# Two-layer perceiver: cross-attention, self-attention, expert and ternary feed-forward layers

A Trainium2 kernel in Tile, and a series of changes to it. Each change is traced through the code, then its result is given.

The kernel keeps eight [128, 512] tiles `g.x` resident in SBUF and takes them through five stages, from `l0_xattn` to `l1_ffn`. In `l1_layer` each step covers one batch and two pairs of heads, one pair to each of its two `p` tiles: `scores` fills `mm` banks by matmul, `copy_predicated` masks them into `p`, and the softmax runs on VectorE and ScalarE. The probabilities of the step before are transposed by `transpose_keys` through `tp` banks into `pT` and `pT_tail` tiles, and `attend` accumulates 13 key blocks into the `acc` bank `po`. Weights stream through the three-slot pool `weights`, while `l1_ffn` rounds four weight units per matrix to ternary values. Tile derives the semaphores from tile accesses, and a tile that finds no free slot waits until the last access of an earlier tile of its tag.

## The inputs

The reference program's inputs, by name, type and shape:

~~~text
x: float32 [16, 64, 512]
ctx_1024: float32 [16, 1601, 512]
mask_Bx1xSxS2_bk1: bool [16, 1, 64, 1601]
L0_xattn_w_sim: float32 [1536]
L0_xattn_b_sim: float32 [1]
L0_xattn_W_qv: float32 [2048, 512]
L0_xattn_b_qv: float32 [512]
L0_attn_Wq: float32 [512, 512]
L0_attn_bq: float32 [512]
L0_attn_Wk: float32 [512, 512]
L0_attn_bk: float32 [512]
L0_attn_Wv: float32 [512, 512]
L0_attn_bv: float32 [512]
L0_attn_Wo: float32 [512, 512]
L0_attn_bo: float32 [512]
L0_ffn_router_w: float32 [512, 8]
L0_ffn_router_b: float32 [8]
L0_ffn_routed_w1: float32 [8, 512, 256]
L0_ffn_routed_w3: float32 [8, 512, 256]
L0_ffn_routed_w2: float32 [8, 256, 512]
L0_ffn_shared_w1: float32 [2, 512, 256]
L0_ffn_shared_w3: float32 [2, 512, 256]
L0_ffn_shared_w2: float32 [2, 256, 512]
L1_xattn_Wq: float32 [512, 512]
L1_xattn_bq: float32 [512]
L1_xattn_Wk: float32 [512, 512]
L1_xattn_bk: float32 [512]
L1_xattn_Wv: float32 [512, 512]
L1_xattn_bv: float32 [512]
L1_xattn_Wo: float32 [512, 512]
L1_xattn_bo: float32 [512]
L1_attn_Wq: float32 [512, 512]
L1_attn_Wk: float32 [512, 512]
L1_attn_Wv: float32 [512, 512]
L1_attn_lq1: float32 [16]
L1_attn_lq2: float32 [16]
L1_attn_lk1: float32 [16]
L1_attn_lk2: float32 [16]
L1_attn_Wo: float32 [512, 512]
L1_attn_bo: float32 [512]
L1_attn_ln1_g: float32 [512]
L1_attn_ln1_b: float32 [512]
L1_attn_ln2_g: float32 [512]
L1_attn_ln2_b: float32 [512]
L1_attn_W1: float32 [2048, 512]
L1_attn_b1: float32 [2048]
L1_attn_W2: float32 [512, 2048]
L1_attn_b2: float32 [512]
L1_ffn_w1: float32 [2048, 512]
L1_ffn_conv_w: float32 [2048, 1, 3]
L1_ffn_conv_b: float32 [2048]
L1_ffn_w2: float32 [512, 2048]
~~~

## The kernel

This version passes the check below. Parts that the changes do not touch are left out, as marked.

~~~python
import math
from contextlib import ExitStack
import concourse.bass as bass
import concourse.tile as tile
from concourse import mybir
from concourse.bass import ds, ts
from concourse.masks import make_identity
from concourse._compat import with_exitstack
F32 = mybir.dt.float32
U8 = mybir.dt.uint8
BF16 = mybir.dt.bfloat16
AF = mybir.ActivationFunctionType
ALU = mybir.AluOpType
AX = mybir.AxisListType
PSUM = bass.MemoryType.PSUM
P = 128
B, S, D, S2 = 16, 64, 512, 1601
NT = B * S // P
NH = 2
TH = NT // NH
NC = D // P
KT = [(k * P, min(P, S2 - k * P)) for k in range((S2 + P - 1) // P)]
KN = [(n * 512, min(512, S2 - n * 512)) for n in range((S2 + 511) // 512)]
NEXP, NSH, FFE = 8, 2, 256
FF = 2048
NF = FF // P
HX, HDX = 16, 32
HA, DA = 16, 16
LAMBDA_INIT = 0.8 - 0.6 * math.exp(-0.3)
EPS = 1e-5
FMAX = 3.4028234663852886e38
MAGIC = 12582912.0
_COLS = {}
# ... lines 34 to 41 left out
NCOLS = _n
_ROWS = {n: i for i, n in enumerate(("b_qv", "a0_bv", "a0_bo", "x1_bo", "a1_bo", "a1_b2"))}
NMISC = 8 + 1 + 4 * DA
class Ctx:
    pass
def load_unit(g, src, pool=None):
    w = (pool or g.wpool).tile([P, NC, 512], F32, tag="w", name="w")
    g.nc.sync.dma_start(out=w, in_=src.rearrange("(c p) n -> p c n", p=P))
    return w
def load_row(g, pool, name):
    r = pool.tile([P, D], F32, tag="row_" + name, name="row_" + name, bufs=1)
    i = _ROWS[name]
    g.nc.sync.dma_start(out=r, in_=g.rows[i : i + 1, :].to_broadcast([P, D]))
    return r
def col(g, name, i):
    at, n = _COLS[name]
    return g.cols[:, at + i : at + i + 1]
def mm(g, tag="mm"):
    return g.ps.tile([P, 512], F32, tag=tag, name="ps_" + tag, bufs=g.psbufs[tag])
def evac(g, out, in_):
    g.turn ^= 1
    if g.turn:
        g.nc.scalar.copy(out, in_)
    else:
        g.nc.vector.tensor_copy(out, in_)
def rstd_of(g, pool, var, n):
    nc = g.nc
    r = pool.tile([P, n], F32, tag=f"ln_rstd{n}", name="ln_rstd")
    nc.vector.tensor_scalar(r, var, EPS, 2.0**-20, ALU.add, ALU.mult)
    nc.scalar.activation(r, r, AF.Sqrt)
    nc.vector.reciprocal(r, r)
    nc.vector.tensor_scalar(r, r, 2.0**-10, None, ALU.mult)
    return r
def ln_stats(g, pool, tiles):
    nc = g.nc
    n = len(tiles)
    mv = pool.tile([P, n, 2], F32, tag=f"ln_mv{n}", name="ln_mv")
    for i, t in enumerate(tiles):
        st = pool.tile([P, 6], F32, tag="ln_st", name="ln_st")
        nc.vector.bn_stats(st, t)
        nc.vector.bn_aggr(mv[:, i, :], st)
    return mv, rstd_of(g, pool, mv[:, :, 1], n)
def ln_apply(g, out, in_, stats, i):
    mv, r = stats
    g.nc.vector.tensor_scalar(
        out, in_, mv[:, i, 0:1], r[:, i : i + 1], ALU.subtract, ALU.mult
    )
def transpose4(g, src):
    pt = mm(g, tag="tp").rearrange("p (c x) -> p c x", c=NC)
    for c in range(NC):
        g.nc.tensor.transpose(pt[:, c, :], src[:, ts(c, P)], g.ident)
    return pt
def norm_half(g, small, upool, tpool, h, keep=False):
    stats = ln_stats(g, small, [g.x[t] for t in range(h * TH, (h + 1) * TH)])
    uT = tpool.tile([P, NC, 512], F32, tag="uT", name="uT")
    us = []
    for i in range(TH):
        u = upool.tile([P, D], F32, tag="u", name="u")
        ln_apply(g, u, g.x[h * TH + i], stats, i)
        evac(g, uT[:, :, ts(i, P)], transpose4(g, u))
        us.append(u)
    return us, uT
def mm_k(g, out, lhs, rhs, n=NC):
    for c in range(n):
        g.nc.tensor.matmul(out, lhsT=lhs(c), rhs=rhs(c), start=(c == 0), stop=(c == n - 1))
def softmax_rows(g, small, p):
    nc = g.nc
    negm = small.tile([P, 1], F32, tag="negm", name="negm")
    nc.vector.tensor_reduce(negm, p, AX.X, ALU.max, negate=True)
    rs = small.tile([P, 1], F32, tag="rs", name="rs")
    nc.scalar.activation(p, p, AF.Exp, bias=negm, accum_out=rs)
    nc.vector.reciprocal(rs, rs)
    return negm, rs
def load_ctx_T(g, pool, b, n):
    k0, w = KN[n]
    tag = "ctxT" if w == 512 else "ctxT_tail"
    t = pool.tile([P, NC, w], F32, tag=tag, name=tag, bufs=None if w == 512 else 2)
    g.nc.sync.dma_start(
        out=t, in_=g.ctx_T[b, :, k0 : k0 + w].rearrange("(c p) k -> p c k", p=P)
    )
    return t
def transpose_keys(g, pool, p, ns=None):
    out = []
    for n in range(len(KN)) if ns is None else ns:
        k0, w = KN[n]
        pt = mm(g, tag="tp").rearrange("p (c x) -> p c x", c=4)
        blocks = (w + P - 1) // P
        tag = "pT" if blocks > 1 else "pT_tail"
        pT = pool.tile([P, blocks, P], F32, tag=tag, name="pT", bufs=None if blocks > 1 else 2)
        for j in range(blocks):
            kw = min(P, w - j * P)
            g.nc.tensor.transpose(pt[:kw, j, :], p[:, k0 + j * P : k0 + j * P + kw], g.ident)
            out.append(pT[:kw, j, :])
        kw = min(P, w)
        evac(g, pT[:kw, :blocks, :], pt[:kw, :blocks, :])
    return out
def residual(g, small, t, ps, row):
    tmp = small.tile([P, D], F32, tag="res", name="res")
    g.nc.vector.tensor_tensor(tmp, ps, row, ALU.add)
    g.nc.gpsimd.tensor_tensor(g.x[t], g.x[t], tmp, ALU.add)
def l0_xattn(g, d):
    nc, tc = g.nc, g.tc
    with ExitStack() as es:
        pool = lambda n, k, **kw: es.enter_context(tc.tile_pool(name=n, bufs=k, **kw))
        one = pool("x0_one", 1)
        small = pool("x0_small", 4)
        upool = pool("x0_u", TH + 2)
        tpool = pool("x0_t", 2)
        kpool = pool("x0_k", 6)
        ppool = pool("x0_p", 2)
        ptpool = pool("x0_pt", 4)
        fpool = pool("x0_f", 2)
        spool = pool("x0_s", 1)
        brow = load_row(g, one, "b_qv")
        bsim = g.misc[:, 8:9]
        wqv = []
        same = one.tile([P, P], F32, tag="same", name="same")
        nc.gpsimd.memset(same, 0.0)
        nc.gpsimd.memset(same[0:S, 0:S], 1.0)
        nc.gpsimd.memset(same[S:P, S:P], 1.0)
        for h in range(NH):
            enc, encT = norm_half(g, small, upool, tpool, h)
            if not wqv:
                wqv = [load_unit(g, d["W_qv"][ts(k, 512), :], own) for k, own in enumerate((None,) * 3 + (one,))]
            encW = one.tile([P, NC, 512], F32, tag="encW", name="encW")
            for c in range(NC):
                nc.vector.tensor_scalar(
# ... lines 169 to 171 left out
            hqT = tpool.tile([P, NC, 512], F32, tag="hqT", name="hqT", bufs=1)
            mcol = small.tile([P, TH], F32, tag="mcol", name="mcol")
            def similarity(i):
                t = h * TH + i
                p = ppool.tile([P, S2], F32, tag="p", name="p")
                for n, (k0, w) in enumerate(KN):
                    ps = mm(g)
                    cT = [load_ctx_T(g, kpool, 2 * t + j, n) for j in range(2)]
                    for c in range(NC):
                        for j in range(2):
# ... lines 182 to 185 left out
                            )
                    nc.scalar.copy(p[:, k0 : k0 + w], ps[:, :w])
                psc = mm(g, tag="acc")
                mm_k(
# ... lines 190 to 196 left out
                )
                return p, rs
            def attended(i, p, rs):
                t = h * TH + i
                pT = transpose_keys(g, ptpool, p)
                po = mm(g, tag="acc")
                for n, (k0, w) in enumerate(KN):
                    kb = (w + P - 1) // P
                    kw = min(P, w)
                    tag = "ctxT" if w == 512 else "ctx_tail"
                    cks = []
                    for j in range(2):
                        ck = kpool.tile(
                            [P, kb, D], F32, tag=tag, name="ck", bufs=None if w == 512 else 2
                        )
                        nc.sync.dma_start(
                            out=ck[:kw],
                            in_=g.ctx[2 * t + j, k0 : k0 + w, :].rearrange(
                                "(k p) d -> p k d", p=kw
                            ),
                        )
                        cks.append(ck)
                    for k in range(kb):
                        kk = n * 4 + k
                        for j in range(2):
                            nc.tensor.matmul(
                                po[ts(j, S), :], lhsT=pT[kk][:, ts(j, S)], rhs=cks[j][:kw, k, :],
                                start=(kk == 0), stop=(kk == len(KT) - 1),
                            )
                hq = fpool.tile([P, D], F32, tag="hq", name="hq")
# ... lines 227 to 229 left out
            for i in range(TH):
                now = similarity(i)
                if before is not None:
                    attended(i - 1, *before)
                before = now
# ... lines 235 to 237 left out
            bt = small.tile([TH, 2, S], F32, tag="bt", name="bt")
            pbv = pb[:TH, :P].rearrange("p (j s) -> p j s", j=2)
            bm = small.tile([TH, 2], F32, tag="bm", name="bm")
# ... lines 241 to 252 left out
            bcol = small.tile([P, TH], F32, tag="bcol", name="bcol")
            nc.vector.tensor_copy(bcol, pb2[:, :TH])
            for i in range(TH):
                t = h * TH + i
                eT, qT = encT[:, :, ts(i, P)], hqT[:, :, ts(i, P)]
                f2 = fpool.tile([P, NC, P], F32, tag="f2", name="f2")
                nc.gpsimd.tensor_tensor(f2, eT, qT, ALU.mult)
                bsel = fpool.tile([P, P], F32, tag="bsel", name="bsel")
# ... lines 261 to 266 left out
                f3 = fpool.tile([P, NC, P], F32, tag="f3", name="f3")
# ... lines 268 to 277 left out
def l0_attn(g, d):
    nc, tc = g.nc, g.tc
    with ExitStack() as es:
        pool = lambda n, k, **kw: es.enter_context(tc.tile_pool(name=n, bufs=k, **kw))
# ... lines 282 to 286 left out
        spool = pool("a0_s", 3)
        wq, wk, wv = (load_unit(g, d["a0_W" + n]) for n in "qkv")
        wo = load_unit(g, d["a0_Wo"], one)
        bv, bo = load_row(g, one, "a0_bv"), load_row(g, one, "a0_bo")
        causal = one.tile([P, P], F32, tag="causal", name="causal")
# ... lines 292 to 297 left out
        for h in range(NH):
            _, uT = norm_half(g, small, upool, tpool, h)
            qT = tpool.tile([P, NC, 512], F32, tag="qT", name="qT")
            kT = tpool.tile([P, NC, 512], F32, tag="kT", name="kT")
# ... lines 302 to 311 left out
            for i in range(TH):
                ps = mm(g)
                mm_k(g, ps, lambda c: uT[:, c, ts(i, P)], lambda c: wv[:, c, :])
                v = vpool.tile([P, D], F32, tag="v", name="v")
                nc.vector.tensor_tensor(v, ps, bv, ALU.add)
                vs.append(v)
            ps_, os_ = [], []
            for i in range(TH):
# ... lines 320 to 325 left out
                p = spool.tile([P, P], F32, tag="p", name="p", bufs=TH + 1)
                nc.vector.tensor_tensor(p, ps[:, :P], causal, ALU.add)
                ps_.append((p, softmax_rows(g, small, p)[1]))
            for i, (p, rs) in enumerate(ps_):
                pt = mm(g, tag="tp")
                nc.tensor.transpose(pt[:, :P], p, g.ident)
                pT = spool.tile([P, P], F32, tag="pT", name="pT")
                nc.scalar.copy(pT, pt[:, :P])
                po = mm(g, tag="acc")
                nc.tensor.matmul(po, lhsT=pT, rhs=vs[i], start=True, stop=True)
                o = spool.tile([P, D], F32, tag="o", name="o", bufs=TH)
                nc.scalar.activation(o, po, AF.Copy, scale=rs)
                os_.append(o)
            for i, o in enumerate(os_):
                oT = spool.tile([P, NC, P], F32, tag="oT", name="oT")
# ... lines 341 to 344 left out
def l0_ffn(g, d):
# ... lines 346 to 348 left out
    with ExitStack() as es:
        pool = lambda n, k, **kw: es.enter_context(tc.tile_pool(name=n, bufs=k, **kw))
# ... lines 351 to 356 left out
        rw = one.tile([P, NC, NEXP], F32, tag="rw", name="rw")
        nc.sync.dma_start(out=rw, in_=d["router_w"])
        before = one.tile([P, NEXP, NEXP], F32, tag="before", name="before")
# ... lines 360 to 364 left out
        for h in range(NH):
            _, uT = norm_half(g, small, upool, tpool, h)
            uTs.append(uT)
            ps = mm(g, tag="tp")
            pl = ps[:, : TH * NEXP].rearrange("p (t e) -> p t e", t=TH)
            for i in range(TH):
                mm_k(g, pl[:, i, :], lambda c: uT[:, c, ts(i, P)], lambda c: rw[:, c, :])
            lg = small.tile(E4, F32, tag="lg", name="lg")
# ... lines 373 to 375 left out
            cnt = small.tile(E4, F32, tag="cnt", name="cnt")
            for i in range(TH):
                a = lg[:, i, :].unsqueeze(1).to_broadcast([P, NEXP, NEXP])
                b = lg[:, i, :].unsqueeze(2).to_broadcast([P, NEXP, NEXP])
                gt = small.tile([P, NEXP, NEXP], F32, tag="gt", name="gt")
                eq = small.tile([P, NEXP, NEXP], F32, tag="eq", name="eq")
# ... lines 382 to 387 left out
            m = small.tile([P, TH], F32, tag="m", name="m")
# ... lines 389 to 391 left out
            gate = small.tile(E4, F32, tag="gate", name="gate")
# ... lines 393 to 395 left out
            nc.vector.tensor_tensor(gate, gate, m.unsqueeze(2).to_broadcast(E4), ALU.mult)
            gates.append(gate)
        for e in range(NEXP + NSH):
            w13 = g.wpool.tile([P, 2, NC, FFE], F32, tag="w", name="w13")
# ... lines 400 to 403 left out
            w2 = w2pool.tile([P, FFE // P, D], F32, tag="w2", name="w2")
            nc.sync.dma_start(out=w2, in_=d["e_w2"][e].rearrange("(c p) n -> p c n", p=P))
            for h in range(NH):
                hT = spool.tile([P, FFE // P, 512], F32, tag="hT", name="hT")
                for f in range(FFE // P):
# ... lines 409 to 412 left out
                    si = spool.tile([P, 512], F32, tag="si", name="si")
                    nc.scalar.activation(si, ps1, AF.Silu)
                    nc.vector.tensor_tensor(hT[:, f, :], si, ps3, ALU.mult)
                for i in range(TH):
# ... lines 417 to 422 left out
                    if e < NEXP:
                        nc.vector.scalar_tensor_tensor(
                            g.x[t], po, gates[h][:, i, e : e + 1], g.x[t], ALU.mult, ALU.add
                        )
                    else:
                        nc.vector.tensor_tensor(g.x[t], po, g.x[t], ALU.add)
KC = [(0, 384), (384, 384), (768, 384), (1152, 449)]
def l1_layer(g, d):
    nc, tc = g.nc, g.tc
    wk, wv = g.wk, g.wv
    NP = HX // 2
    with ExitStack() as es:
        pool = lambda n, k, **kw: es.enter_context(tc.tile_pool(name=n, bufs=k, **kw))
        one = pool("l1_one", 1)
        small = pool("l1_small", 2)
        cpool = pool("x1_c", 3)
        kpool = pool("x1_k", 6)
        vpool = pool("x1_v", 16)
        mpool = pool("x1_m", 1)
        ppool = pool("x1_p", 4)
        ptpool = pool("x1_pt", 6)
        spool = pool("x1_s", 1)
        apool = pool("a1_s", 1)
        prod = pool("a1_prod", 2)
        x1bo = load_row(g, one, "x1_bo")
        a1bo, b2 = load_row(g, one, "a1_bo"), load_row(g, one, "a1_b2")
        parity = one.tile([P, 2], F32, tag="parity", name="parity")
        nc.gpsimd.memset(parity, 0.0)
        for r in range(4):
            nc.gpsimd.memset(parity[ts(r, HDX), r % 2 : r % 2 + 1], float(HDX) ** -0.5)
        spread = one.tile([NP, 2, NC, P], F32, tag="spread", name="spread")
        nc.gpsimd.memset(spread, 0.0)
        for j in range(2):
            for pl in range(2):
                nc.gpsimd.memset(spread[:, j, :, ds((2 * pl + j) * HDX, HDX)], 1.0)
            nc.gpsimd.affine_select(
                out=spread[:, j], in_=spread[:, j], compare_op=ALU.is_equal, fill=0.0,
                base=0, pattern=[[-2, NC], [-1, 2], [0, 2 * HDX]], channel_multiplier=1,
            )
        lam = one.tile([P, 2], F32, tag="lam", name="lam")
        lq = g.misc[:, 9 : 9 + 4 * DA].rearrange("p (k q d) -> p k q d", k=2, q=2)
        lprod = one.tile([P, 2, DA], F32, tag="lprod", name="lprod")
# ... lines 465 to 470 left out
        zero = one.tile([P, 1], F32, tag="zero", name="zero")
        nc.gpsimd.memset(zero, 0.0)
        ctxs, kTs, vs = {}, {}, {}
        def load_ctx(b):
            for n, (k0, w) in enumerate(KC):
                tag = "ctxT" if n < 3 else "ctxT_last"
                t = cpool.tile([P, NC, w], F32, tag=tag, name=tag, bufs=None if n < 3 else 1)
                nc.sync.dma_start(
                    out=t, in_=g.ctx_T[b, :, k0 : k0 + w].rearrange("(c p) k -> p c k", p=P)
                )
                ctxs[b, n] = t
        def project_k(b, f, n):
            w = KC[n][1]
            ps = mm(g)
            mm_k(g, ps[:, :w], lambda c: wk[:, c, ts(f, P)], lambda c: ctxs[b, n][:, c, :])
            tag = "kT" if n < 3 else "kT_last"
            kT = kpool.tile([P, w], F32, tag=tag, name=tag, bufs=None if n < 3 else 2)
            nc.scalar.activation(kT, ps[:, :w], AF.Identity, bias=col(g, "x1_bk", f))
            kTs[b, f, n] = kT
        def project_v(b, half, n):
            k0, w = KC[n]
            for k in range((w + P - 1) // P):
                kw = min(P, w - k * P)
# ... lines 494 to 499 left out
                v = vpool.tile([P, 256], F32, tag="v", name="v")
                evac(g, v[:kw], ps[:kw, :256])
                vs[b, half, k0 // P + k] = v[:kw]
        def queries(t):
            u = apool.tile([P, D], F32, tag="z", name="u")
            ln_apply(g, u, g.x[t], ln_stats(g, small, [g.x[t]]), 0)
            uT = apool.tile([P, NC, P], F32, tag="hT", name="uT", bufs=2)
            evac(g, uT, transpose4(g, u))
            wq = load_unit(g, d["x1_Wq"])
            ps = mm(g).rearrange("p (f x) -> p f x", f=NC)
            for f in range(NC):
                mm_k(g, ps[:, f, :], lambda c: wq[:, c, ts(f, P)], lambda c: uT[:, c, :])
            qT = spool.tile([P, NC, P], F32, tag="qT", name="qT", bufs=2)
            at, n = _COLS["x1_bq"]
            nc.vector.tensor_tensor(
                qT, ps, g.cols[:, at : at + n].unsqueeze(2).to_broadcast([P, NC, P]), ALU.add
            )
            return qT
        def prepare(b, qT):
            mk = mpool.tile([P, S2], U8, tag="mk", name="mk")
            for j in range(2):
                nc.sync.dma_start(out=mk[ts(j, S), :], in_=g.mask[b])
            nc.vector.tensor_scalar(mk, mk, 0.0, None, ALU.is_equal)
            qbd = spool.tile([P, NC, 2, S], F32, tag="qbd", name="qbd", bufs=2)
            for j in range(2):
                nc.vector.tensor_scalar(
                    qbd[:, :, j, :], qT[:, :, ts(b % 2, S)], parity[:, j : j + 1], None, ALU.mult
                )
            return mk, qbd
        def scores(b, f, ns, ps_, mk, qbd):
            banks = [(n, j, mm(g)) for n in ns for j in range(2)]
            for n, j, bank in reversed(banks):
                nc.tensor.matmul(
                    bank[:, : KC[n][1]],
                    lhsT=qbd[ts(j, 2 * HDX), f].rearrange("p j s -> p (j s)"),
                    rhs=kTs[b, f, n][ts(j, 2 * HDX), :],
                    start=True, stop=True,
                )
            for n, j, bank in banks:
                k0, w = KC[n]
                nc.vector.copy_predicated(
                    ps_[j][:, k0 : k0 + w], mk[:, k0 : k0 + w], bank[:, :w]
                )
        def attend(b, f, pTs, po):
            for k in reversed(range(len(KT))):
                for j in (1, 0):
                    nc.tensor.matmul(
                        po[ts(j, 2 * HDX), ts(f, P)],
                        lhsT=vs[b, f // 2, k][:, ts(2 * (f % 2) + j, 2 * HDX)], rhs=pTs[j][k],
                        start=(k == len(KT) - 1), stop=(k == 0),
                    )
        otile = {}
        def finish(b, po, rs8):
            t, hb = divmod(b, 2)
            pt = mm(g, tag="tp")
            nc.tensor.transpose(pt[:NP, :P], rs8, g.ident)
            rsT = small.tile([NP, P], F32, tag="rsT", name="rsT")
            nc.vector.tensor_copy(rsT, pt[:NP, :P])
            pr = mm(g, tag="tp")
            for f in range(NC):
                for j in range(2):
                    nc.tensor.matmul(
                        pr[:, ts(f, S)], lhsT=spread[:, j, f, :], rhs=rsT[:, ts(j, S)],
                        start=(j == 0), stop=(j == 1),
                    )
            rb = spool.tile([P, NC, S], F32, tag="rb", name="rb")
            nc.scalar.copy(rb.rearrange("p f s -> p (f s)"), pr[:, : NC * S])
            if hb == 0:
                otile[t] = spool.tile([P, NC, P], F32, tag="oT", name="oT")
            oT = otile[t]
            pv = po.rearrange("p (f j s) -> p f j s", f=NC, j=2)
            for r in range(4):
                rows = ts(r, HDX)
                nc.vector.tensor_tensor(
                    oT[rows, :, ts(hb, S)], pv[rows, :, r % 2, :], rb[rows], ALU.mult
                )
            if hb == 0:
                return
            wo = load_unit(g, d["x1_Wo"])
            at, n = _COLS["x1_bv"]
            nc.vector.tensor_tensor(
                oT, oT, g.cols[:, at : at + n].unsqueeze(2).to_broadcast([P, NC, P]), ALU.add
            )
            py = mm(g, tag="acc")
            mm_k(g, py, lambda c: oT[:, c, :], lambda c: wo[:, c, :])
            residual(g, spool, t, py, x1bo)
            otile.pop(t)
        CH = 2
        def products(q, k, out, n, split):
            kv = k.rearrange("p (j d) -> p j d", d=16).unsqueeze(1).to_broadcast([P, CH, 32, 16])
            for i in range(n // CH):
                pr = prod.tile([P, CH, 32, 16], F32, tag="prod", name="prod")
                qv = q[:, ts(i, CH), :]
                eng = nc.gpsimd if i % split == split - 1 else nc.vector
                eng.tensor_tensor(pr, qv.unsqueeze(2).to_broadcast([P, CH, 32, 16]), kv, ALU.mult)
                nc.vector.tensor_reduce(
                    out[:, ts(i, CH * 32)], pr.rearrange("p i j d -> p (i j) d"), AX.X, ALU.add
                )
                if i % 4 == 3:
                    yield
        def norm_T(src, gname, bname):
            z = apool.tile([P, D], F32, tag="z", name="z")
            ln_apply(g, z, src, ln_stats(g, small, [src]), 0)
            pt = transpose4(g, z)
            dst = apool.tile([P, NC, P], F32, tag="hT", name="hT", bufs=2)
            for c in range(NC):
                nc.scalar.activation(
                    dst[:, c, :], pt[:, c, :], AF.Identity,
                    scale=col(g, gname, c), bias=col(g, bname, c),
                )
            return dst
        def later(t):
            u = apool.tile([P, D], F32, tag="u", name="u")
# ... lines 613 to 615 left out
            for n, s in (("q", float(DA) ** -0.5), ("k", 1.0), ("v", 1.0)):
                w = load_unit(g, d["a1_W" + n])
                ps = mm(g)
                mm_k(g, ps, lambda c: hT[:, c, :], lambda c: w[:, c, :])
                o = apool.tile([P, D], F32, tag="qkv" + n, name="qkv")
                nc.scalar.activation(o, ps, AF.Copy, scale=s)
                qkv.append(o)
            q, k, v = qkv
            yield
            att = apool.tile([P, 32, 32], F32, tag="att", name="att")
            raw = att.rearrange("p i j -> p (i j)")
            yield from products(q.rearrange("p (i d) -> p i d", d=16), k, raw, 32, 3)
            nan = apool.tile([P, 32 * 32], U8, tag="nan", name="nan")
# ... lines 629 to 631 left out
            m = small.tile([P, 32], F32, tag="am", name="am")
# ... lines 633 to 649 left out
            o = apool.tile([P, D], F32, tag="qkvq", name="o")
            yield from products(a2, v, o, HA, 2)
            o3 = o.rearrange("p (a d) -> p a d", a=HA)
            big = small.tile([P, HA], F32, tag="big", name="big")
            nc.vector.tensor_reduce(big, o3, AX.X, ALU.max, apply_absolute_value=True)
            nc.vector.tensor_scalar(big, big, 1.0, None, ALU.max)
            inv = small.tile([P, HA], F32, tag="inv", name="inv")
            nc.vector.reciprocal(inv, big)
            nc.vector.tensor_tensor(o3, o3, inv.unsqueeze(2).to_broadcast([P, HA, 32]), ALU.mult)
            sq = apool.tile([P, D], F32, tag="z", name="sq")
            nc.scalar.activation(sq, o, AF.Square)
            r = small.tile([P, HA], F32, tag="rms", name="rms")
# ... lines 662 to 672 left out
            oT = apool.tile([P, NC, P], F32, tag="hT", name="oT", bufs=2)
            evac(g, oT, transpose4(g, o))
            wo = load_unit(g, d["a1_Wo"])
            py = mm(g)
            mm_k(g, py, lambda c: oT[:, c, :], lambda c: wo[:, c, :])
# ... lines 678 to 684 left out
            for k in range(4):
                w = load_unit(g, d["W1T"][:, ts(k, 512)])
                ps = mm(g).rearrange("p (f x) -> p f x", f=4)
                hid = apool.tile([P, 4, P], F32, tag="hid", name="hid", bufs=2)
                for f in range(4):
# ... lines 690 to 692 left out
                    )
                w = load_unit(g, d["W2T"][ts(k, 512), :])
                for f in range(4):
                    nc.tensor.matmul(
# ... lines 697 to 703 left out
        qT = queries(0)
        for n in range(len(KC)):
            project_k(0, 0, n)
        pending = None
        behind = iter(())
        for b in range(B):
            if b % 2 == 0 and b > 0:
                qT = qT_next
            mk, qbd = prepare(b, qT)
            for f in range(NC):
                bk, fk = divmod(b * NC + f + 1, NC)
                ahead = (lambda n: project_k(bk, fk, n)) if bk < B else (lambda n: None)
                ps_ = []
                for j in range(2):
                    p = ppool.tile([P, S2], F32, tag="p", name="p")
                    nc.gpsimd.memset(p, -1e15)
                    ps_.append(p)
                scores(b, f, (0, 1), ps_, mk, qbd)
                if pending is not None:
                    first = transpose_keys(g, ptpool, pending[2][0], (0, 1))
                scores(b, f, (2, 3), ps_, mk, qbd)
                rs = [softmax_rows(g, small, p)[1] for p in ps_]
                if pending is not None:
                    pTs = [
                        first + transpose_keys(g, ptpool, pending[2][0], (2, 3)),
                        transpose_keys(g, ptpool, pending[2][1]),
                    ]
                    attend(*pending[:2], pTs, pending[3])
                    if f == 0:
                        finish(b - 1, *pending[3:])
                if f == 0:
                    po = mm(g, tag="acc")
                    rs8 = small.tile([P, NP], F32, tag="rs8", name="rs8")
                for j in range(2):
                    nc.vector.tensor_copy(rs8[:, 2 * f + j : 2 * f + j + 1], rs[j])
                for n in range(len(KC)):
                    ahead(n)
                    if f % 2 == 0:
                        project_v(b, f // 2, n)
                if f == 2 and b + 1 < B:
                    load_ctx(b + 1)
                if b % 2 == 1 and f == 1 and b + 1 < B:
                    qT_next = queries(b // 2 + 1)
                pending = (b, f, ps_, po, rs8)
                if b % 2 == 0 and b > 0 and f == 0:
                    behind = later(b // 2 - 1)
                for _ in range(2):
                    next(behind, None)
            for _ in behind if b % 2 == 1 else ():
                pass
        pTs = [transpose_keys(g, ptpool, p) for p in pending[2]]
        attend(*pending[:2], pTs, pending[3])
        finish(B - 1, *pending[3:])
        for _ in later(NT - 1):
            pass
def l1_ffn(g, d, out):
    nc, tc = g.nc, g.tc
    with ExitStack() as es:
        pool = lambda n, k, **kw: es.enter_context(tc.tile_pool(name=n, bufs=k, **kw))
        one = pool("f1_one", 1)
        small = pool("f1_small", 4)
        upool = pool("f1_u", 3)
        tpool = pool("f1_t", 2)
        spool = pool("f1_s", 3)
        hpool = pool("f1_h", 1)
        wpool = pool("f1_w", 1)
        def load(name, k):
            src = d[name][:, ts(k, 512)] if name == "w1T" else d[name][ts(k, 512), :]
            return load_unit(g, src, None if k < 3 else wpool)
        def ternary(name):
            ws = [load(name, k) for k in range(4)]
            part = small.tile([P, 4], F32, tag="wpart", name="wpart")
            for k, w in enumerate(ws):
                nc.vector.tensor_reduce(
                    part[:, k : k + 1], w, AX.XY, ALU.add, apply_absolute_value=True
                )
            ps = mm(g, tag="tp")
            nc.tensor.matmul(ps[:, :4], lhsT=g.ones, rhs=part, start=True, stop=True)
            inv = one.tile([P, 1], F32, tag="inv" + name, name="inv")
            nc.vector.tensor_reduce(inv, ps[:, :4], AX.X, ALU.add)
            nc.vector.tensor_scalar(inv, inv, 1.0 / (D * FF), EPS, ALU.mult, ALU.max)
            sc = one.tile([P, 1], F32, tag="sc" + name, name="sc")
            nc.vector.reciprocal(sc, inv)
            out = []
            for k, w in enumerate(ws):
                wb = one.tile([P, NC, 512], BF16, tag=f"b{name}{k}", name="wb")
                nc.vector.tensor_scalar(w, w, sc, 1.0, ALU.mult, ALU.min)
                nc.vector.tensor_scalar(w, w, -1.0, MAGIC, ALU.max, ALU.add)
                nc.vector.tensor_scalar(wb, w, MAGIC, None, ALU.subtract)
                out.append(wb)
            return out, inv
        def across(row):
            pb = mm(g, tag="tp")
            for i in range(TH):
                dg = spool.tile([P, P], F32, tag="dg", name="dg")
                nc.vector.tensor_scalar(dg, g.ident, row[:, i : i + 1], None, ALU.mult)
                nc.tensor.matmul(pb[:, ts(i, P)], lhsT=g.ones, rhs=dg, start=True, stop=True)
            return pb
        def scale_of(amax, n, tag):
            sc = small.tile([P, n], F32, tag=tag, name=tag)
            inv = small.tile([P, n], F32, tag=tag + "i", name=tag + "i")
            nc.vector.tensor_scalar(sc, amax, EPS, None, ALU.max)
            nc.vector.reciprocal(sc, sc)
            nc.vector.tensor_scalar(sc, sc, 127.0, None, ALU.mult)
            nc.vector.reciprocal(inv, sc)
            return sc, inv
        identb = one.tile([P, P], BF16, tag="identb", name="identb")
        nc.vector.tensor_copy(identb, g.ident)
        w1, inv1 = ternary("w1T")
        w2, inv2 = ternary("w2T")
        for h in range(NH):
            stats = ln_stats(g, small, [g.x[h * TH + i] for i in range(TH)])
            uT = tpool.tile([P, NC, 512], BF16, tag="uT", name="uT")
            amax = small.tile([P, TH], F32, tag="amax1", name="amax1")
            us = []
            for i in range(TH):
                u = upool.tile([P, D], F32, tag="u", name="u", bufs=TH + 1)
# ... lines 821 to 823 left out
                )
                us.append(u)
            sc, inv = scale_of(amax, TH, "sc1")
            for i in range(TH):
                nc.vector.tensor_scalar(us[i], us[i], sc[:, i : i + 1], MAGIC, ALU.mult, ALU.add)
                q = upool.tile([P, D], BF16, tag="q", name="q")
                nc.vector.tensor_scalar(q, us[i], MAGIC, None, ALU.subtract)
                pt = g.ps.tile([P, NC, P], BF16, tag="tp", name="ps_tq", bufs=g.psbufs["tp"])
# ... lines 832 to 835 left out
            invb = spool.tile([P, 512], F32, tag="invb", name="invb", bufs=2)
            nc.scalar.copy(invb, across(inv))
            sT = hpool.tile([P, NF, 512], F32, tag="sT", name="sT")
            big = hpool.tile([P, 4, 512], F32, tag="big", name="big")
            nb = 512 // S
            for f in range(NF):
# ... lines 842 to 847 left out
                hs = spool.tile([P, nb, S], F32, tag="hs", name="hs")
                nc.vector.tensor_tensor(hs.rearrange("p b s -> p (b s)"), ps, invb, ALU.mult)
                y = spool.tile([P, nb, S], F32, tag="y", name="y")
# ... lines 851 to 867 left out
            top = spool.tile([P, 512], F32, tag="top", name="top", bufs=1)
            nc.vector.tensor_reduce(top, big.rearrange("p f t -> p t f"), AX.X, ALU.max)
            amax = small.tile([P, TH], F32, tag="amax2", name="amax2")
# ... lines 871 to 873 left out
            scb = spool.tile([P, 512], F32, tag="scb", name="scb", bufs=2)
            nc.scalar.copy(scb, across(sc))
            qT = hpool.tile([P, NF, 512], BF16, tag="qT", name="qT")
# ... lines 877 to 879 left out
            for i in range(TH):
# ... lines 881 to 886 left out
                o = spool.tile([P, D], F32, tag="out", name="o")
# ... lines 888 to 891 left out
def start(ctx, tc, d):
# ... lines 893 to 896 left out
    const = ctx.enter_context(tc.tile_pool(name="const", bufs=1))
    g.wpool = ctx.enter_context(tc.tile_pool(name="weights", bufs=3))
    g.wk, g.wv = (const.tile([P, NC, 512], F32, tag="x1w" + n, name="x1w") for n in "kv")
    g.ps = ctx.enter_context(tc.tile_pool(name="psum", bufs=2, space=PSUM))
    g.psbufs = {"mm": 4, "tp": 2, "acc": 2}
    g.x = []
    for t in range(NT):
        xt = const.tile([P, D], F32, tag=f"x{t}", name="xt")
        nc.sync.dma_start(out=xt, in_=d["x"][ts(t, P), :])
        g.x.append(xt)
    g.ident = const.tile([P, P], F32, tag="ident", name="ident")
    make_identity(nc, g.ident)
    g.ones = const.tile([P, P], F32, tag="ones", name="ones")
    nc.gpsimd.memset(g.ones, 1.0)
    g.cols = const.tile([P, NCOLS], F32, tag="cols", name="cols")
    nc.sync.dma_start(out=g.cols, in_=d["cols"])
    g.misc = const.tile([P, NMISC], F32, tag="misc", name="misc")
    nc.sync.dma_start(out=g.misc, in_=d["misc"].to_broadcast([P, NMISC]))
    return g
@with_exitstack
def perceiver_kernel(ctx: ExitStack, tc: tile.TileContext, d: dict, out: bass.AP):
    g = start(ctx, tc, d)
    l0_xattn(g, d)
    l0_attn(g, d)
    l0_ffn(g, d)
    l1_layer(g, d)
    l1_ffn(g, d, out)
def layout(i):
    import numpy as np
    def columns(v):
        return np.asarray(v).reshape(-1, P).T
    a = {}
    a["x"] = np.asarray(i["x"]).reshape(B * S, D)
# ... lines 930 to 973 left out
    a["W2T"] = np.asarray(i["L1_attn_W2"]).T
    a["w1T"] = np.asarray(i["L1_ffn_w1"]).T
    a["w2T"] = np.asarray(i["L1_ffn_w2"]).T
    return {n: np.ascontiguousarray(v) for n, v in a.items()}
def kernel(**inputs):
    import concourse.bacc as _bacc
# ... lines 980 to 982 left out
    for name, a in layout(inputs).items():
        arrays[f"in_{name}_dram"] = a
        d[name] = nc.dram_tensor(
            f"in_{name}_dram", a.shape, mybir.dt.from_np(a.dtype), kind="ExternalInput"
        ).ap()
    out = nc.dram_tensor("out_0_dram", (B * S, D), F32, kind="ExternalOutput").ap()
    with tile.TileContext(nc) as tc:
        perceiver_kernel(tc, d, out)
    r = _run(nc, [arrays], core_ids=[0])
    return r.results[0]["out_0_dram"].reshape(B, S, D)
~~~

## The check

Each version is built for the chip and then run in the instruction-level simulator with its race detector on. The run must end, and the outputs must be finite and agree with the reference within bounds. A version can fail by a data race (a PSUM bank conflict among them), a semaphore race, a deadlock, NaN or inf, wrong values, a read of memory that it has not written, or a refusal by the build. The simulator fills memory that was never written with NaN and refuses most reads of bytes that still belong to an earlier tile. Tile gives a tile its slot at its first write; tiles of one tag take their slots in the order in which the code first writes them, while other ready work may be reordered; a deadlock over slots is found when the kernel is built.

## Change 1, to the kernel above

This one passes the check and is taken as given; some later changes start from it.

~~~diff
--- before.py
+++ after.py
@@ -528,7 +528,7 @@
             return mk, qbd
         def scores(b, f, ns, ps_, mk, qbd):
             banks = [(n, j, mm(g)) for n in ns for j in range(2)]
-            for n, j, bank in reversed(banks):
+            for n, j, bank in banks:
                 nc.tensor.matmul(
                     bank[:, : KC[n][1]],
                     lhsT=qbd[ts(j, 2 * HDX), f].rearrange("p j s -> p (j s)"),
@@ -541,12 +541,12 @@
                     ps_[j][:, k0 : k0 + w], mk[:, k0 : k0 + w], bank[:, :w]
                 )
         def attend(b, f, pTs, po):
-            for k in reversed(range(len(KT))):
-                for j in (1, 0):
+            for k in range(len(KT)):
+                for j in range(2):
                     nc.tensor.matmul(
                         po[ts(j, 2 * HDX), ts(f, P)],
                         lhsT=vs[b, f // 2, k][:, ts(2 * (f % 2) + j, 2 * HDX)], rhs=pTs[j][k],
-                        start=(k == len(KT) - 1), stop=(k == 0),
+                        start=(k == 0), stop=(k == len(KT) - 1),
                     )
         otile = {}
         def finish(b, po, rs8):
@@ -719,15 +719,13 @@
                     nc.gpsimd.memset(p, -1e15)
                     ps_.append(p)
                 scores(b, f, (0, 1), ps_, mk, qbd)
+                pTs = []
                 if pending is not None:
-                    first = transpose_keys(g, ptpool, pending[2][0], (0, 1))
+                    pTs.append(transpose_keys(g, ptpool, pending[2][0]))
                 scores(b, f, (2, 3), ps_, mk, qbd)
                 rs = [softmax_rows(g, small, p)[1] for p in ps_]
                 if pending is not None:
-                    pTs = [
-                        first + transpose_keys(g, ptpool, pending[2][0], (2, 3)),
-                        transpose_keys(g, ptpool, pending[2][1]),
-                    ]
+                    pTs.append(transpose_keys(g, ptpool, pending[2][1]))
                     attend(*pending[:2], pTs, pending[3])
                     if f == 0:
                         finish(b - 1, *pending[3:])
~~~

## Change 2, to the kernel above

~~~diff
--- before.py
+++ after.py
@@ -541,8 +541,8 @@
                     ps_[j][:, k0 : k0 + w], mk[:, k0 : k0 + w], bank[:, :w]
                 )
         def attend(b, f, pTs, po):
-            for k in reversed(range(len(KT))):
-                for j in (1, 0):
+            for k in range(len(KT)):
+                for j in range(2):
                     nc.tensor.matmul(
                         po[ts(j, 2 * HDX), ts(f, P)],
                         lhsT=vs[b, f // 2, k][:, ts(2 * (f % 2) + j, 2 * HDX)], rhs=pTs[j][k],
~~~

The change makes `attend` walk `k` and `j` upward instead of downward and leaves the `start` and `stop` expressions as they are. Two things are to be checked: whether every `pT` and `pT_tail` slice is written before the matmul that reads it, and whether the matmul with `start` set is the first one issued into each region of `po`.

`first` holds eight slices, from `n` 0 and 1, and the call with `(2, 3)` adds four and one, so `pTs[0]` has 13 entries; the plain call gives `pTs[1]` 13 as well. Six `pT` slots and two `pT_tail` slots hold all of them at once, and each matmul depends on the `evac` of its slice. Walking upward reads nothing early.

The first matmul of `attend(0, 0, ...)` has `k` 0 and `j` 0, and `start=(k == len(KT) - 1)` compares 0 with 12, which is false. Its target is a new `po` in one of two `acc` slots, through which `l0_attn` alone has passed at least eight matmul outputs. The Trainium skill, page "PSUM — Partial Sum Buffer", states that a matmul without start adds where the written bit is set, and that stop clears no bit. So this matmul reads bytes that `po` never wrote and that still belong to an earlier tile.

The same expression sets `start` on `k` 12, the thirteenth term of each region, which overwrites the twelve before it. That comes 24 matmuls later, so the illegal read is met first; a chip would give wrong sums.

Verdict: it reads memory that it has not written, or goes out of bounds.

Result: the version read memory that it had not written, or went out of bounds.

~~~text
RuntimeError: Attempt to read data for psum tensor ps_acc_3613 (id: 373) accessed memory that's potentially conflicting with
  - ps_acc_3418 (line 60, id: 357)
~~~

## Change 3, to the kernel above

~~~diff
--- before.py
+++ after.py
@@ -440,7 +440,7 @@
         vpool = pool("x1_v", 16)
         mpool = pool("x1_m", 1)
         ppool = pool("x1_p", 4)
-        ptpool = pool("x1_pt", 6)
+        ptpool = pool("x1_pt", 5)
         spool = pool("x1_s", 1)
         apool = pool("a1_s", 1)
         prod = pool("a1_prod", 2)
~~~

The change lowers the buffer count of `ptpool` in `l1_layer` from six to five, while `attend` keeps its descending order over `k`. Two things are to be checked: whether the sixth `pT` tile of a step can get a slot without waiting on a matmul that itself needs that tile, and whether `pT_tail` keeps enough slots under its own count.

One step writes six `pT` tiles: head pair 0 gives three of 512 keys in its two `transpose_keys` calls, then head pair 1 gives three. The five slots go to all three of head pair 0 and to `n` 0 and 1 of head pair 1. The sixth tile is head pair 1's `n` 2, which holds `pTs[1][8]` to `pTs[1][11]`.

`attend` begins at `k` 12 with `j` 1 and then 0, which of the transposed tiles read only the two `pT_tail` ones. Its third matmul, `k` 11 with `j` 1, reads `pTs[1][11]` in the sixth tile. All its writes fall in the one bank of `po` and keep their code order, so `k` 11 with `j` 0 and everything after stand behind it. None of the five held tiles has had a reader yet. The `evac` into the sixth tile waits for a slot, the slot for a matmul behind `k` 11 with `j` 1, and that matmul for the sixth tile. The first `attend`, for `b` 0 and `f` 0, already closes the circle.

`pT_tail` has its own `bufs=2` for two tails a step. That suffices, but it lends no slot to `pT`.

Verdict: it deadlocks.

Result: the version deadlocked.

~~~text
DeadlockException: Deadlock detected!
Tile mk_4267 (needed by I-4268, InstDMACopy from kernel.py::521) is waiting for a slot of tag 'mk' (without tag= or offset=, a tile's tag is its name) of pool 'x1_m' (bufs=1); all of that tag's slots are held by mk_3568.
Tile ctxT_last_4121 (needed by I-4122, InstDMACopy from kernel.py::478) is waiting for a slot of tag 'ctxT_last' (without tag= or offset=, a tile's tag is its name) of pool 'x1_c' (bufs=1); all of that tag's slots are held by ctxT_last_3499.
Tile w_5416 (needed by I-5417, InstDMACopy from kernel.py::49) is waiting for a slot of tag 'w' (without tag= or offset=, a tile's tag is its name) of pool 'weights' (bufs=3); all of that tag's slots are held by w_4693, w_5241, w_5407.
[cut]
~~~

## Change 4, on top of change 1

This one passes the check and is taken as given; a later change starts from it.

~~~diff
--- before.py
+++ after.py
@@ -120,14 +120,12 @@
         out=t, in_=g.ctx_T[b, :, k0 : k0 + w].rearrange("(c p) k -> p c k", p=P)
     )
     return t
-def transpose_keys(g, pool, p, ns=None):
+def transpose_keys(g, pool, p):
     out = []
-    for n in range(len(KN)) if ns is None else ns:
-        k0, w = KN[n]
+    for n, (k0, w) in enumerate(KN):
         pt = mm(g, tag="tp").rearrange("p (c x) -> p c x", c=4)
+        pT = pool.tile([P, 4, P], F32, tag="pT", name="pT")
         blocks = (w + P - 1) // P
-        tag = "pT" if blocks > 1 else "pT_tail"
-        pT = pool.tile([P, blocks, P], F32, tag=tag, name="pT", bufs=None if blocks > 1 else 2)
         for j in range(blocks):
             kw = min(P, w - j * P)
             g.nc.tensor.transpose(pt[:kw, j, :], p[:, k0 + j * P : k0 + j * P + kw], g.ident)
@@ -149,7 +147,7 @@
         tpool = pool("x0_t", 2)
         kpool = pool("x0_k", 6)
         ppool = pool("x0_p", 2)
-        ptpool = pool("x0_pt", 4)
+        ptpool = pool("x0_pt", 5)
         fpool = pool("x0_f", 2)
         spool = pool("x0_s", 1)
         brow = load_row(g, one, "b_qv")
@@ -440,7 +438,7 @@
         vpool = pool("x1_v", 16)
         mpool = pool("x1_m", 1)
         ppool = pool("x1_p", 4)
-        ptpool = pool("x1_pt", 6)
+        ptpool = pool("x1_pt", 5)
         spool = pool("x1_s", 1)
         apool = pool("a1_s", 1)
         prod = pool("a1_prod", 2)
~~~

## Change 5, on top of change 4

~~~diff
--- before.py
+++ after.py
@@ -762,10 +762,8 @@
         tpool = pool("f1_t", 2)
         spool = pool("f1_s", 3)
         hpool = pool("f1_h", 1)
-        wpool = pool("f1_w", 1)
         def load(name, k):
-            src = d[name][:, ts(k, 512)] if name == "w1T" else d[name][ts(k, 512), :]
-            return load_unit(g, src, None if k < 3 else wpool)
+            return load_unit(g, d[name][:, ts(k, 512)] if name == "w1T" else d[name][ts(k, 512), :])
         def ternary(name):
             ws = [load(name, k) for k in range(4)]
             part = small.tile([P, 4], F32, tag="wpart", name="wpart")
~~~

The change removes the `f1_w` pool, so that all four weight units of each `ternary` call come from `g.wpool`. Two things are to be checked: whether the fourth `w` tile can get a slot while the first three still await quantisation by `sc`, and whether `load` still picks the right slice of `w1T` and `w2T` for each `k`.

`load_unit` without a pool allocates tag `"w"` from `g.wpool`, opened with `name="weights", bufs=3`, and `ternary` now asks it for four units. In the call for `w1T`, units 0, 1 and 2 take the three slots and are reduced into `part` columns 0 to 2. Those reductions do not end the tiles' lives: the quantisation loop reads every `w` again, and its first line, `nc.vector.tensor_scalar(w, w, sc, 1.0, ALU.mult, ALU.min)`, needs `sc`.

`sc` is the reciprocal of `inv`, `inv` sums `ps[:, :4]`, and `ps` comes from one matmul with `rhs=part`, so all four columns must exist. Column 3 is the reduction of unit 3. Its DMA waits for a slot, the slots wait for quantisation, quantisation waits for `sc`, and `sc` waits for unit 3. Four tiles must live at once in three slots, so the circle never opens.

The slices themselves are right: `k` 0 to 3 select 512 columns of `w1T` or 512 rows of `w2T`, which together cover `FF` = 2048. The build stops on the slots.

Verdict: it deadlocks.

Result: the version deadlocked.

~~~text
DeadlockException: Deadlock detected!
Tile q_19382 (needed by I-19383, InstTensorScalarPtr from kernel.py::824) is waiting for a slot of tag 'q' (without tag= or offset=, a tile's tag is its name) of pool 'f1_u' (bufs=3); all of that tag's slots are held by q_19355, q_19364, q_19373.
Tile w_19250 (needed by I-19251, InstDMACopy from kernel.py::49) is waiting for a slot of tag 'w' (without tag= or offset=, a tile's tag is its name) of pool 'weights' (bufs=3); all of that tag's slots are held by w_19244, w_19246, w_19248.
If the tiles on a line above must be live at the same time, raise bufs= for their tag or give some of them another tag.
  line 983, in kernel: with tile.TileContext(nc) as tc:
~~~

## Change 6, to the kernel above

~~~diff
--- before.py
+++ after.py
@@ -440,7 +440,7 @@
         vpool = pool("x1_v", 16)
         mpool = pool("x1_m", 1)
         ppool = pool("x1_p", 4)
-        ptpool = pool("x1_pt", 6)
+        ptpool = pool("x1_pt", 5)
         spool = pool("x1_s", 1)
         apool = pool("a1_s", 1)
         prod = pool("a1_prod", 2)
@@ -541,12 +541,12 @@
                     ps_[j][:, k0 : k0 + w], mk[:, k0 : k0 + w], bank[:, :w]
                 )
         def attend(b, f, pTs, po):
-            for k in reversed(range(len(KT))):
-                for j in (1, 0):
+            for k in range(len(KT)):
+                for j in range(2):
                     nc.tensor.matmul(
                         po[ts(j, 2 * HDX), ts(f, P)],
                         lhsT=vs[b, f // 2, k][:, ts(2 * (f % 2) + j, 2 * HDX)], rhs=pTs[j][k],
-                        start=(k == len(KT) - 1), stop=(k == 0),
+                        start=(k == 0), stop=(k == len(KT) - 1),
                     )
         otile = {}
         def finish(b, po, rs8):
~~~

The change lowers `ptpool` in `l1_layer` to five buffers and makes `attend` run upward over `k` and `j`, with `start` and `stop` moved to match. Two things are to be checked: whether the first `pT` tile's readers can finish before the sixth `pT` tile needs its slot, and whether `start` falls on the first matmul issued into each region of `po`.

A step gives tag `pT` three tiles of head pair 0 and then three of head pair 1. Five fill the slots; the sixth, head pair 1's `n` 2, holds `pTs[1][8]` to `pTs[1][11]`. Head pair 0's `n` 0 tile is read at `k` 0 to 3 with `j` 0, so its last reader is the seventh matmul of `attend`. Those seven read `pTs[0][0]` to `pTs[0][3]` and `pTs[1][0]` to `pTs[1][2]`, in tiles already written, and `vs` from an earlier step. They take no `tp` bank. Being ready, they may be scheduled ahead of the waiting copy, and the slot they free goes to the sixth tile, first read at `k` 8. `pT_tail` keeps `bufs=2` for its two tiles.

Each region of `po` receives `k` 0 to 12 in order, and `start=(k == 0)` marks the first. By the Trainium skill, page "PSUM — Partial Sum Buffer", a start clears bits only in the quadrants it writes. `j` 0 has partitions 0 to 63 and `j` 1 has 64 to 127, so neither open group disturbs the other, and finished columns of earlier `f` keep their data.

Verdict: it passes the check.

Result: the version passed the check.

## Change 7, on top of change 1

This one passes the check and is taken as given; later changes start from it.

~~~diff
--- before.py
+++ after.py
@@ -120,10 +120,9 @@
         out=t, in_=g.ctx_T[b, :, k0 : k0 + w].rearrange("(c p) k -> p c k", p=P)
     )
     return t
-def transpose_keys(g, pool, p, ns=None):
+def transpose_keys(g, pool, p):
     out = []
-    for n in range(len(KN)) if ns is None else ns:
-        k0, w = KN[n]
+    for n, (k0, w) in enumerate(KN):
         pt = mm(g, tag="tp").rearrange("p (c x) -> p c x", c=4)
         blocks = (w + P - 1) // P
         tag = "pT" if blocks > 1 else "pT_tail"
~~~

## Change 8, on top of change 7

~~~diff
--- before.py
+++ after.py
@@ -763,10 +763,8 @@
         tpool = pool("f1_t", 2)
         spool = pool("f1_s", 3)
         hpool = pool("f1_h", 1)
-        wpool = pool("f1_w", 1)
         def load(name, k):
-            src = d[name][:, ts(k, 512)] if name == "w1T" else d[name][ts(k, 512), :]
-            return load_unit(g, src, None if k < 3 else wpool)
+            return load_unit(g, d[name][:, ts(k, 512)] if name == "w1T" else d[name][ts(k, 512), :])
         def ternary(name):
             ws = [load(name, k) for k in range(4)]
             part = small.tile([P, 4], F32, tag="wpart", name="wpart")
~~~

The change deletes the separate `f1_w` pool and has `load` take each of the four units from the default pool of `load_unit`. Two things are to be checked: whether the reduction of `ws[3]` into `part` can run before any earlier `w` tile is released, and whether the `w` tiles of `w1T` are all released for the loads of `w2T`.

The matmul `nc.tensor.matmul(ps[:, :4], lhsT=g.ones, rhs=part, start=True, stop=True)` reads four columns of `part`, one per unit, and `sc` is computed from its result through `inv`. Each `w` tile is read by its reduction and then by three `tensor_scalar` instructions, the first of which takes `sc`. So no tile of `ws` is released before the reduction of `ws[3]` has run.

That reduction needs `ws[3]` loaded. `load_unit(g, ...)` draws on `g.wpool`, whose `bufs=3` are held by `ws[0]`, `ws[1]` and `ws[2]` of `w1T`. The DMA for `ws[3]` waits for a release, the release waits for `sc`, and `sc` waits for `ws[3]`. The first place fails, and the first `ternary` call cannot go on.

The last reader of a `w1T` unit is `nc.vector.tensor_scalar(wb, w, MAGIC, None, ALU.subtract)`, after which nothing uses it. These lines are never reached. The `w2T` units come behind `ws[3]` of `w1T` in the tag's order of first writes, so they get no slot either. The scheduler is left with a deadlock.

Verdict: it deadlocks.

Result: the version deadlocked.

~~~text
DeadlockException: Deadlock detected!
Tile q_19382 (needed by I-19383, InstTensorScalarPtr from kernel.py::825) is waiting for a slot of tag 'q' (without tag= or offset=, a tile's tag is its name) of pool 'f1_u' (bufs=3); all of that tag's slots are held by q_19355, q_19364, q_19373.
Tile w_19250 (needed by I-19251, InstDMACopy from kernel.py::49) is waiting for a slot of tag 'w' (without tag= or offset=, a tile's tag is its name) of pool 'weights' (bufs=3); all of that tag's slots are held by w_19244, w_19246, w_19248.
If the tiles on a line above must be live at the same time, raise bufs= for their tag or give some of them another tag.
  line 984, in kernel: with tile.TileContext(nc) as tc:
~~~
